# A change to a kernel

A Trainium2 kernel in raw Bass. Each change is traced through the code before it is run; then its result is given, and at the end why.

## The inputs

From the reference program:

~~~python
kernel_name = 'mk_gps_d1_gnn_r32_7830a0'
~~~

The reference program's inputs, by name, type and shape:

~~~text
x: float32 [3125, 256]
src: int32 [53125]
dst: int32 [53125]
edge_type_64: int32 [53125]
L0_gnn_query_emb: float32 [256]
L0_gnn_Wq: float32 [256, 256]
L0_gnn_bq: float32 [256]
L0_gnn_Wk: float32 [256, 256]
L0_gnn_bk: float32 [256]
L0_gnn_Wv: float32 [256, 256]
L0_gnn_bv: float32 [256]
L0_gnn_rel_w: float32 [64, 64]
L0_gnn_Wo: float32 [256, 256]
L0_gnn_bo: float32 [256]
L0_gnn_gamma: float32 [256]
L0_gnn_beta: float32 [256]
L0_mix_Wq: float32 [256, 256]
L0_mix_Wkv: float32 [512, 256]
L0_mix_Wproj: float32 [256, 256]
L0_mix_bproj: float32 [256]
L0_ffn_gate_w: float32 [256, 8]
L0_ffn_gate_b: float32 [8]
L0_ffn_W1: float32 [8, 256, 512]
L0_ffn_b1: float32 [8, 512]
L0_ffn_W2: float32 [8, 512, 256]
L0_ffn_b2: float32 [8, 256]
~~~

## The kernel

This version passes the check below. Parts that the changes do not touch are left out, as marked.

~~~python
from contextlib import ExitStack
import concourse.bass as bass
from concourse import mybir
F32 = mybir.dt.float32
BF16 = mybir.dt.bfloat16
I32 = mybir.dt.int32
ALU = mybir.AluOpType
ACT = mybir.ActivationFunctionType
AX = mybir.AxisListType
P = 128
N = 3125
C = 256
NT = (N + P - 1) // P
E_REAL = 53125
ET = (E_REAL + P - 1) // P
H, D = 4, 64
NREL = 64
MD = 32
NS = ET + NT - 1
SC = 4
SP_ = NS // SC
G = 4
NG = NS // G
# ... lines 24 to 29 stand in the diff
LAST = N - (NT - 1) * P
HC = HID // P
W1C = 2 * HID + HC
SLOTS = 128
# ... lines 34 to 38 left out
assert SC * SP_ == NS and NG * G == NS and NG % UN == 0 and UN % RG == 0 and RV == UN and UN % 2 == 0
class Seq:
    def __init__(self, eng, sem, base=0, per=None):
        self.eng, self.sem, self.base, self.n, self.per = eng, sem, base, 0, per
# ... lines 43 to 48 left out
def wait(eng, sem, count):
    if isinstance(count, int) and count <= 0:
        return
    eng.wait_ge(sem, count)
# ... lines 53 to 58 left out
def phase_project(nc, sem, T, d):
    s_ld, s_bias, s_id, s_one, s_v, s_sq, s_a, s_p = (sem("pj_" + n) for n in
# ... lines 61 to 65 left out
    X, W, WQM, rstd, nmr = T["X"], T["W"], T["WQM"], T["rstd"], T["nmr"]
# ... lines 67 to 69 left out
    XT_ = NT // XQ
    s_x = [sem(f"pj_x{c}") for c in range(XQ)]
    with nc.Block() as block:
        @block.sync
        def _(sp):
# ... lines 75 to 78 left out
            for j, n in enumerate(("g_Wq", "g_Wk", "g_Wv")):
                sp.dma_start(W[:, :, j * C:(j + 1) * C], d[n].rearrange("(k p) n -> p k n", p=P)).then_inc(s_ld, 16)
            sp.dma_start(W[:, :, 3 * C:5 * C], d["m_WkvT"].rearrange("(k p) n -> p k n", p=P)).then_inc(s_ld, 16)
            sp.dma_start(WQM[:, :, :], d["m_WqT"].rearrange("(k p) n -> p k n", p=P)).then_inc(s_ld, 16)
            for j, n in enumerate(("g_bq", "g_bk", "g_bv")):
                sp.dma_start(T["brow"][0:1, j * C:(j + 1) * C], d[n].rearrange("(a n) -> a n", a=1)).then_inc(s_ld, 16)
            for k in range(2):
                sp.dma_start(T["qe"][:, k:k + 1], d["g_query"][k * P:(k + 1) * P].rearrange("(p a) -> p a", a=1)).then_inc(s_ld, 16)
            for c in range(1, XQ):
                load_x(c)
            def store(i, h):
                sp.wait_ge(s_kvb, 2 * i + 2)
                sp.dma_start(d["ktab"][i * P:(i + 1) * P, :], kvb[:, h, 0:C]).then_inc(s_kv[h], 16)
                sp.dma_start(d["vtab"][i * P:(i + 1) * P, :], kvb[:, h, C:2 * C]).then_inc(s_kv[h], 16)
# ... lines 93 to 113 left out
        def _(v):
# ... lines 115 to 122 left out
            v.tensor_scalar(T["ident"][:, :], T["iota_f"][:, :], T["iota_p"][:, 0:1], None, ALU.is_equal).then_inc(s_one, 1)
# ... lines 124 to 128 left out
            def statistics(c):
                t0, t1 = c * XT_, (c + 1) * XT_
# ... lines 131 to 155 left out
            def evacuate(i, h):
# ... lines 157 to 164 left out
                v.scalar_tensor_tensor(out=T["QT"][:, :, i * P:(i + 1) * P], in0=ps_n[:, h, 2, C:2 * C].rearrange("p (a c) -> p a c", a=2),
                                       scalar=0.0, in1=ex[:, h, C:2 * C].rearrange("p (a c) -> p a c", a=2), op0=ALU.max, op1=ALU.add).then_inc(s_v, 1)
                wait(v, s_ctx, i - 1)
                v.scalar_tensor_tensor(out=kb[:, h, :], in0=ps_n[:, h, 1, C:2 * C], scalar=0.0, in1=ex[:, h, 0:C], op0=ALU.max,
                                       op1=ALU.add).then_inc(s_v, 1)
                q.n += 2
                v.wait_ge(s_v, q.n)
# ... lines 172 to 182 left out
            v.tensor_copy(T["CTX"][:, :, :], ps_c[:, :, :]).then_inc(s_v, 1)
        @block.scalar
        def _(a):
            def deviation(c):
                a.wait_ge(s_sq, c + 3)
                r = rstd[:, c * XT_:(c + 1) * XT_]
                a.activation(r, r, ACT.Sqrt).then_inc(s_a, 1)
            def copy_turned(i, h):
                a.wait_ge(s_t, i + 1)
                wait(a, s_mm, i)
                a.copy(xnT[:, h, :, :], ps_t[:, :, :]).then_inc(s_tc, 1)
            def parts(i, h):
                a.wait_ge(s_mm, i + 2)
                wait(a, s_k, i - 1)
                a.activation(ex[:, h, 0:C], ps_n[:, h, 1, C:2 * C], ACT.Relu, scale=-1.0).then_inc(s_r, 1)
                a.activation(ex[:, h, C:2 * C], ps_n[:, h, 2, C:2 * C], ACT.Relu, scale=-1.0).then_inc(s_r, 1)
                wait(a, s_ctx, i - 1)
                a.copy(vb[:, h, :, 0:P], ps_n[:, h, 2, 0:C].rearrange("p (a c) -> p a c", a=2)).then_inc(s_vb, 1)
# ... lines 201 to 212 left out
        def _(pe):
            pe.wait_ge(s_one, 3)
            pe.wait_ge(s_ld, 160)
            pe.wait_ge(s_sq, 2)
# ... lines 217 to 223 left out
            def turn(i, h):
                pe.wait_ge(s_xn, i + 1)
                wait(pe, s_tc, i)
                pe.transpose(ps_t[:, 0, :], xnb[:, i % 3, 0:P], T["ident"][:, :])
                pe.transpose(ps_t[:, 1, :], xnb[:, i % 3, P:C], T["ident"][:, :]).then_inc(s_t, 1)
            def project(i, h):
                pe.wait_ge(s_tc, i + 1)
                wait(pe, s_k, i - 1)
                wait(pe, s_vb, i - 1)
# ... lines 233 to 247 left out
            turn(0, 0)
            for i in range(NT):
                if i + 1 < NT:
                    turn(i + 1, (i + 1) % 2)
                project(i, i % 2)
                if i:
                    context(i - 1, (i - 1) % 2)
            context(NT - 1, (NT - 1) % 2)
# ... lines 256 to 267 stand in the diff
    with nc.Block() as block:
        @block.sync
        def _(sp):
            sp.dma_start(T["last_i"][0:1, :], d["edges"][:, P - 1:P].rearrange("t a -> a t"), allow_slow_non_contiguous=True).then_inc(s_ld, 16)
            sp.dma_start(T["WP"][:, :, :], d["m_WprojT"].rearrange("(k p) n -> p k n", p=P)).then_inc(s_wp, 16)
            sp.wait_ge(s_rdy, 2)
            for c in range(SC):
                sp.dma_start(d["dl_rows"][c * SP_:(c + 1) * SP_, :], rows[0:SP_, 0, c, :]).then_inc(s_st, 16)
                sp.dma_start(d["ty_rows"][c * SP_:(c + 1) * SP_, :], rows[0:SP_, 1, c, :]).then_inc(s_st, 16)
            sp.wait_ge(s_st, 2 * SC * 16)
        @block.gpsimd
        def _(pool):
            pool.iota(T["t_i"][0:1, :], [[1, ET]], base=0, channel_multiplier=0).then_inc(s_io, 1)
            pool.iota(T["s_i"][:, :], [[SP_, SC]], base=0, channel_multiplier=1).then_inc(s_io, 1)
            pool.iota(T["bd_o"][:, :], [[0, P]], base=0, channel_multiplier=1).then_inc(s_li, 1)
# ... lines 283 to 289 stand in the diff
            v.wait_ge(s_li, 2)
            ql(v.tensor_scalar(T["bd_o"][:, :], T["bd_o"][:, :], 5, None, ALU.logical_shift_right))
            ql(v.tensor_scalar(T["bd_e"][:, :], T["bd_e"][:, :], 5, None, ALU.logical_shift_right))
            ql(v.tensor_tensor(T["BD"][:, :], T["bd_o"][:, :], T["bd_e"][:, :], ALU.is_equal))
            for a in range(2):
                ql(v.tensor_scalar(T["KS"][:, a, :], T["BD"][:, ::MD], T["CTX"][:, a, P:P + 1], None, ALU.mult))
                v.tensor_tensor(T["CB"][:, a, :], T["CTX"][:, a, 0:P], T["BD"][:, :], ALU.mult).then_inc(s_cb, 1)
            v.wait_ge(s_ld, 16)
            v.wait_ge(s_io, 2)
# ... lines 299 to 302 left out
            v.tensor_tensor(T["st"][0:1, 1:ET], T["st"][0:1, 1:ET], T["hi"][0:1, 0:ET - 1], ALU.add).then_inc(s_rdy, 1)
            q(v.tensor_copy(T["s_f"][:, :], T["s_i"][:, :]))
            v.wait_ge(s_pe, 1)
            for c in range(SC):
                q(v.tensor_scalar(T["junk"][:, :], T["ps_a"][:, 0:ET], T["s_f"][:, c:c + 1], None, ALU.is_le, ALU.add,
# ... lines 308 to 310 left out
            v.tensor_copy(T["tI"][:, :], T["cnt"][:, :]).then_inc(s_cp, 1)
            q(v.tensor_scalar(T["b128"][:, :], T["bS"][:, :], float(P), None, ALU.mult))
            v.wait_ge(s_pe, 2)
            q(v.tensor_scalar(T["qRow"][0:1, :], T["ps_a"][0:1, 0:NS], float(3 * C), None, ALU.mult))
# ... lines 315 to 321 stand in the diff
                q(v.tensor_scalar(DL[0:R, c, :], DL[0:R, c, :], T["b128"][0:R, c:c + 1], -1.0, ALU.subtract, ALU.max))
                q(v.tensor_scalar(DL[0:R, c, :], DL[0:R, c, :], float(P), None, ALU.min))
                q(v.tensor_scalar(T["valid"][0:R, c, :], DL[0:R, c, :], 0.0, None, ALU.is_ge))
                q(v.tensor_scalar(T["junk"][0:R, 0:P], DL[0:R, c, :], float(P), None, ALU.is_lt))
                q(v.tensor_tensor(T["valid"][0:R, c, :], T["valid"][0:R, c, :], T["junk"][0:R, 0:P], ALU.mult))
                for nb, pen in ((1, "penf"), (2, "penb")):
                    q(v.tensor_tensor(T[pen][0:R, c, :], EI[0:R, c, 0:P], EI[0:R, c, nb * P:(nb + 1) * P], ALU.not_equal))
# ... lines 329 to 331 left out
                q(v.tensor_copy(T["srow"][0:R, c, :], EI[0:R, c, 3 * P:4 * P]))
                q(v.tensor_copy(rows[0:R, 1, c, :], EI[0:R, c, 4 * P:5 * P]))
                q(v.tensor_copy(rows[0:R, 0, c, :], DL[0:R, c, :]))
            v.engine_nop().then_inc(s_rdy, 1)
            rd = T["rd"]
            v.wait_ge(s_nd, 1)
# ... lines 338 to 344 stand in the diff
                v.tensor_tensor(QT[:, a, n0:n0 + w], QT[:, a, n0:n0 + w], T["ps_d"][:, j % 2, 0:w], ALU.mult).then_inc(s_ra, 1)
            v.wait_ge(s_mp, 2)
            v.tensor_copy(T["M"][:, :, :], T["ps_m2"][:, :].rearrange("p (a c) -> p a c", a=2)).then_inc(s_m, 1)
# ... lines 348 to 357 stand in the diff
            pe.matmul(T["ps_a"][:, 0:ET], T["onesr"][0:1, :], T["st"][0:1, :], start=True, stop=True).then_inc(s_pe, 1)
            pe.wait_ge(s_cb, 2)
            for a in range(2):
                m = pe.transpose(T["ps_m2"][:, a * P:(a + 1) * P], T["CB"][:, a, :], T["ident"][:, :])
            m.then_inc(s_mp, 1)
            pe.wait_ge(s_v, 12)
            for c in range(SC):
                m = pe.transpose(T["ps_a"][0:1, c * SP_:(c + 1) * SP_], T["bS"][0:SP_, c:c + 1], T["ident"][0:SP_, 0:SP_])
            m.then_inc(s_pe, 1)
# ... lines 367 to 370 left out
            m.then_inc(s_nd, 1)
            pe.wait_ge(s_wp, 16)
            pe.wait_ge(s_ct, 1)
            for a in range(2):
                m = pe.matmul(T["ps_m2"][:, a * C:(a + 1) * C], T["CT"][:, a, :], T["WP"][:, a, :], start=True, stop=True)
            m.then_inc(s_mp, 1)
            pe.wait_ge(s_rdy, 2)
            for c in range(SC):
                pe.transpose(T["ps_a"][:, c * SP_:(c + 1) * SP_], T["srow"][0:SP_, c, :], T["ident"][0:SP_, 0:SP_])
                m = pe.transpose(T["ps_b"][:, c * SP_:(c + 1) * SP_], DL[0:SP_, c, :], T["ident"][0:SP_, 0:SP_])
            m.then_inc(s_pe, 1)
            for j, (a, n0, w) in enumerate(CH):
# ... lines 383 to 389 stand in the diff
        body(0, u)
    with eng.Fori(1, NG // UN, 1) as j:
        for u in range(UN):
            body(j, u)
def landed(ring, j, u):
    return 16 * G * (j * (UN // ring) + u // ring + 1)
def feed_group(a, T, ixs, s_ix, s_used, ring, g, u):
    wait(a, s_used, g - ring + 1)
    a.copy(ixs[:, u % ring, :], T["SRC"][:, bass.ds(g * G, G)]).then_inc(s_ix, 1)
def gather_group(pool, table, ixs, rows, s_ix, s_g, ring, j, u):
    pool.wait_ge(s_ix, UN * j + u + 1)
    pool.nop(nofuse=True)
    for k in range(G):
        c0 = ((u % ring) * G + k) * C
        pool.indirect_dma_start(rows[:, c0:c0 + C], None, table,
                                bass.IndirectOffsetOnAxis(ap=ixs[:, u % ring, k:k + 1], axis=0)).then_inc(s_g[u % ring], 16)
def gather_rows(pool, table, ixs, rows, s_ix, s_g, ring, first=0):
    for u in range(first, UN):
        gather_group(pool, table, ixs, rows, s_ix, s_g, ring, 0, u)
# ... lines 409 to 419 stand in the diff
            sp.dma_start(T["rel"][:, :], d["g_rel_w"]).then_inc(s_ld, 16)
            def group(j, u):
                g, h = UN * j + u, u % 2
                wait(sp, s_oh, 2 * g - 2)
                sp.dma_start(T["dlb"][:, h, :], d["dl_rows"][bass.ds(g * G, G), :].rearrange("s e -> (s e)").unsqueeze(0).broadcast_to([P, G * P])).then_inc(s_bc[h], 16)
                sp.dma_start(T["tyb"][:, h, :], d["ty_rows"][bass.ds(g * G, G), :].rearrange("s e -> (s e)").unsqueeze(0).broadcast_to([NREL, G * P])).then_inc(s_bc[h], 16)
# ... lines 426 to 435 stand in the diff
            def group(j, u):
                g, h = UN * j + u, u % 2
                pe.wait_ge(s_oh, 2 * g + 2)
                wait(pe, s_pr, g - 1)
                at = load_values(nc, mybir.EngineType.PE, T["qRow"][0:1, bass.ds(g * G, G)], (NT - 1) * 3 * C)
                for k in range(G):
                    for n in range(3):
                        pe.matmul(T["ps_qe"][:, h, k, :], T["PT"][:, h, k * P:(k + 1) * P], T["Q3"][:, bass.ds(at[k] + n * C, C)],
                                  start=(n == 0), stop=(n == 2))
                    for n in range(3):
                        m = pe.matmul(T["ps_u"][:, h, k, :], T["OT"][:, h, k * P:(k + 1) * P], T["rel3"][:, n, :],
                                      start=(n == 0), stop=(n == 2))
                m.then_inc(s_q, 1)
            each_group(pe, group)
        @block.vector
        def _(v):
            v.wait_ge(s_ld, 16)
            q = Seq(v, s_rel)
            q(v.tensor_scalar(T["rel"][:, :], T["rel"][:, :], 0.2, None, ALU.mult))
            q(v.tensor_copy(T["rel3"][:, 0, :], T["rel"][:, :]))
            q(v.tensor_tensor(T["rel"][:, :], T["rel"][:, :], T["rel3"][:, 0, :], ALU.subtract))
            q(v.tensor_copy(T["rel3"][:, 1, :], T["rel"][:, :]))
            q(v.tensor_tensor(T["rel"][:, :], T["rel"][:, :], T["rel3"][:, 1, :], ALU.subtract))
            q(v.tensor_copy(T["rel3"][:, 2, :], T["rel"][:, :]))
            def onehots(j, u):
                g, h = UN * j + u, u % 2
                v.wait_ge(s_bc[h], 32 * (j * (UN // 2) + u // 2 + 1))
                wait(v, s_q, g - 1)
                v.tensor_scalar(T["PT"][:, h, :], T["dlb"][:, h, :], T["iota_p"][:, 0:1], None, ALU.is_equal).then_inc(s_oh, 1)
                v.tensor_scalar(T["OT"][:, h, :], T["tyb"][:, h, :], T["iota_p"][0:NREL, 0:1], None, ALU.is_equal).then_inc(s_oh, 1)
            def modify(j, u):
                g, h = UN * j + u, u % 2
                v.wait_ge(s_g[u % RG], landed(RG, j, u))
                v.wait_ge(s_q, g + 1)
                wait(v, s_done, g - 1)
                KG = T["KG"][:, (u % RG) * G * C:(u % RG + 1) * G * C]
                v.tensor_tensor(T["KU"][:, h, :].rearrange("p (s h d) -> p s h d", s=G, h=H), KG.rearrange("p (s h d) -> p s h d", s=G, h=H),
                                T["ps_u"][:, h, :, :].unsqueeze(2).broadcast_to([P, G, H, D]), ALU.add).then_inc(s_ku, 1)
            def multiply(j, u):
                g, h = UN * j + u, u % 2
                v.wait_ge(s_ku, g + 1)
                v.tensor_tensor(T["KU"][:, h, :], T["KU"][:, h, :], T["ps_qe"][:, h, :, :].rearrange("p s c -> p (s c)"), ALU.mult).then_inc(s_pr, 1)
            def reduce(j, u):
                g, h = UN * j + u, u % 2
                v.wait_ge(s_pr, g + 1)
                v.tensor_reduce(T["S"][:, bass.ds(g * G * H, G * H)], T["KU"][:, h, :].rearrange("p (x d) -> p x d", d=D), AX.X, ALU.add).then_inc(s_done, 1)
# ... lines 482 to 505 left out
def phase_softmax_weights(nc, sem, T, d, s_ix, s_g):
    s_v, s_pe, s_in, s_lr, s_e, s_c, s_x, s_ev = (sem("sm_" + n) for n in
# ... lines 508 to 516 left out
    with nc.Block() as block:
        @block.tensor
        def _(pe):
# ... lines 520 to 522 left out
            m.then_inc(s_pe, 1)
# ... lines 524 to 550 left out
        def _(v):
# ... lines 552 to 556 left out
            def direction(w, src, out, pen, edge, end, order):
# ... lines 558 to 570 left out
                else:
                    q(v.tensor_tensor_scan(E4[0:H, ::-1], T["E2"][0:H, 1, ::-1], T["E2"][0:H, 0, ::-1], -BIG, ALU.add, ALU.max))
                    q(v.memset(CR[0:H, NS - 1:NS], -BIG))
                    v.tensor_copy(CR[0:H, 0:NS - 1], E4[0:H, 1:NS]).then_inc(s_c, 1)
                v.wait_ge(s_pe, w + 2)
# ... lines 576 to 582 left out
            v.wait_ge(s_pe, 4)
            for c in range(SC):
                q(v.tensor_copy(S4[:, c, :, :], T["ps_s"][:, c, :].rearrange("p (h s) -> p h s", h=H)[:, :, 0:R]))
def phase_aggregate(nc, sem, T, d, s_ix, s_g):
    s_oh, s_w, s_wc, s_o, s_acc = (sem("ag_" + n) for n in ("onehots", "weighted", "weights", "products", "added"))
    A = C + H
    WV = T["WV"]
    with nc.Block() as block:
        @block.scalar
        def _(a):
            def group(j, u, more=True):
                g, h = UN * j + u, u % 2
                wait(a, s_o, (g - 1) * G)
                a.copy(WV[:, h, :, C:A], T["S"][:, bass.ds(g * G * H, G * H)].rearrange("p (k h) -> p k h", h=H)).then_inc(s_wc, 1)
                if more:
                    feed_group(a, T, T["ixv"], s_ix, s_w, RV, g + RV, u)
# ... lines 599 to 609 left out
        def _(pe):
            def group(j, u):
                g, h = UN * j + u, u % 2
                pe.wait_ge(s_oh, (g + 1) * G)
                pe.wait_ge(s_w, g + 1)
                pe.wait_ge(s_wc, g + 1)
                wait(pe, s_acc, (g - 1) * G)
                for k in range(G):
                    pe.matmul(T["ps_o"][:, h * G + k, 0:A], T["PM"][:, h, k, :], WV[:, h, k, :], start=True, stop=True).then_inc(s_o, 1)
            each_group(pe, group)
        @block.vector
        def _(v):
            def blocks(j, u):
                return load_values(nc, mybir.EngineType.DVE, T["aRow"][0:1, bass.ds((UN * j + u) * G, G)], (NT - 1) * A)
            def add(j, u, k, at):
                g, h = UN * j + u, u % 2
                v.wait_ge(s_o, g * G + k + 1)
                if k or u or not isinstance(j, int):
                    v.wait_ge(s_acc, g * G + k)
                acc = T["ACC"][:, bass.ds(at, A)]
                v.tensor_tensor(acc, acc, T["ps_o"][:, h * G + k, 0:A], ALU.add).then_inc(s_acc, 1)
            def weigh(j, u, before=None):
                g, h = UN * j + u, u % 2
                wait(v, s_o, (g - 1) * G)
                at = blocks(*before) if before else None
                for k in range(G):
                    v.tensor_scalar(T["PM"][:, h, k, :], T["iota_f"][:, :], T["DC"][:, bass.ds(g * G + k, 1)], None, ALU.is_equal).then_inc(s_oh, 1)
                    if before:
                        add(*before, k, at[k])
                v.wait_ge(s_g[u % RV], landed(RV, j, u))
                v.tensor_tensor(WV[:, h, :, 0:C].rearrange("p k (x d) -> p k x d", d=D),
                                T["VG"][:, (u % RV) * G * C:(u % RV + 1) * G * C].rearrange("p (k x d) -> p k x d", d=D, x=H),
                                T["S"][:, bass.ds(g * G * H, G * H)].rearrange("p (k x) -> p k x", x=H).unsqueeze(3).broadcast_to([P, G, H, D]), ALU.mult).then_inc(s_w, 1)
# ... lines 643 to 655 left out
def phase_combine(nc, sem, T, d):
    s_ld, s_i, s_v, s_a, s_t, s_tc, s_pr, s_q, s_sq, s_rc, s_xf, s_ms, s_xn, s_pb, s_yn, s_yg, s_xt = (sem("cb_" + n) for n in
        ("loads", "iota", "vector", "deviation",
         "turned", "turned_copied", "products", "mixed", "variance", "inverse_deviation", "normed",
         "messages", "first_normed", "biases_added", "second_normed", "scaled", "rows_stored"))
    A = C + H
    CT_ = 5
    NC_ = NT // CT_
# ... lines 664 to 674 stand in the diff
    acc3 = ACC[:, :].rearrange("p (t a) -> p t a", a=A)
    def chunk(t, c):
        return t[:, c * CT_:(c + 1) * CT_, :]
    def over_chunk(row):
        return row.unsqueeze(1).broadcast_to([P, CT_, C])
# ... lines 680 to 685 stand in the diff
                sp.dma_start(T["bias2"][:, j, :], d[n].rearrange("(a n) -> a n", a=1).broadcast_to([P, C])).then_inc(s_ld, 16)
# ... lines 687 to 693 stand in the diff
                sp.dma_start(d["xtab"][c * CT_ * P:(c + 1) * CT_ * P, :].rearrange("(t p) c -> p t c", p=P), chunk(Y, c)).then_inc(s_xt, 16)
            sp.wait_ge(s_xt, 16 * NC_)
        @block.gpsimd
        def _(pool):
            pool.iota(T["rank_i"][:, :], [[-1, NEXP]], base=NEXP, channel_multiplier=0).then_inc(s_i, 1)
            pool.wait_ge(s_ld, 16 * 7)
            pool.tensor_tensor(T["bias2"][:, 1, :], T["bias2"][:, 1, :], T["beta"][:, :], ALU.add).then_inc(s_i, 1)
            pool.wait_ge(s_i, 2)
            def biases(c):
                pool.wait_ge(s_xn, (c + 1) * CT_)
                pool.tensor_tensor(chunk(Y, c), chunk(Y, c), over_chunk(T["bias2"][:, 0, :]), ALU.add).then_inc(s_pb, 1)
                pool.tensor_tensor(chunk(X, c), chunk(X, c), over_chunk(T["bias2"][:, 1, :]), ALU.add).then_inc(s_pb, 1)
            biases(0)
            biases(1)
            for c in range(NC_):
                if c + 2 < NC_:
                    biases(c + 2)
                pool.wait_ge(s_yn, (c + 1) * CT_)
                pool.tensor_tensor(chunk(Y, c), chunk(Y, c), over_chunk(T["gamma"][:, :]), ALU.mult).then_inc(s_yg, 1)
        @block.vector
        def _(v):
# ... lines 715 to 721 left out
            def messages(c):
# ... lines 723 to 727 left out
                v.wait_ge(s_vt[c], 16)
# ... lines 729 to 731 left out
            def head(i):
                v.wait_ge(s_pr, place["head", i] + 1)
                v.wait_ge(s_pb, 2 * (i // CT_) + 2)
                v.tensor_tensor(Y[:, i, :], Y[:, i, :], ps_y[:, i % 3, 0:C], ALU.add).then_inc(s_v, 1)
                v.tensor_tensor(X[:, i, :], X[:, i, :], ps_y[:, i % 3, C:2 * C], ALU.add).then_inc(s_q, 1)
                q.n += 1
                v.wait_ge(s_v, q.n)
# ... lines 739 to 753 stand in the diff
                v.tensor_scalar(nmr[:, t0:t1], nmr[:, t0:t1], -1.0, None, ALU.mult).then_inc(s_rc, 1)
            def residual(c):
                v.wait_ge(s_yg, c + 1)
                v.wait_ge(s_q, (c + 1) * CT_)
                q(v.tensor_tensor(chunk(X, c), chunk(X, c), chunk(Y, c), ALU.add))
                for t in tiles(c):
                    v.bn_stats(T["stats2"][:, t, :], X[:, t, :]).then_inc(s_v, 1)
                q.n += CT_
            def second_norm(c):
                v.wait_ge(s_rc, len(norms))
# ... lines 764 to 783 stand in the diff
            q(v.tensor_tensor(LG[:, :, :], T["ps_s2"][:, 0:NT * NEXP].rearrange("p (t e) -> p t e", e=NEXP),
                              T["gb"][:, :].unsqueeze(1).broadcast_to([P, NT, NEXP]), ALU.add))
            q(v.tensor_reduce(mx[:, :], LG[:, :, :], AX.X, ALU.max))
            v.tensor_tensor(LG[:, :, :], LG[:, :, :], b3(mx), ALU.subtract).then_inc(s_sq, 1)
            v.wait_ge(s_a, len(norms) + 1)
# ... lines 789 to 801 left out
        def _(a):
            def first_norm(c):
                for i in tiles(c):
                    a.activation(Y[:, i, :], X[:, i, :], ACT.Identity, scale=rstd[:, i:i + 1], bias=nmr[:, i:i + 1]).then_inc(s_xn, 1)
            def turned(item):
                n = place[item]
                a.wait_ge(s_t, n + 1)
                wait(a, s_pr, n - 1)
                a.copy(mT[:, n % 2, :, :], ps_t2[:, n % 2, 0:C].rearrange("p (k n) -> p k n", k=2)).then_inc(s_tc, 1)
            norms = []
            def deviation(c):
                norms.append(c)
                a.wait_ge(s_sq, len(norms))
                r = rstd[:, c * CT_:(c + 1) * CT_]
                a.activation(r, r, ACT.Sqrt).then_inc(s_a, 1)
            def scale_rows(i):
# ... lines 818 to 836 stand in the diff
        def _(pe):
            pe.wait_ge(s_ld, 16 * 7)
            def turn(n):
                stage, i = order[n]
                if stage == "head":
                    pe.wait_ge(s_ms, i // CT_ + 1)
                    rows = acc3[:, i, 0:C]
                else:
                    pe.wait_ge(s_xf, i + 1)
                    rows = Y[:, i, :]
                wait(pe, s_tc, n - 1)
                for k in range(2):
                    m = pe.transpose(ps_t2[:, n % 2, k * P:(k + 1) * P], rows[:, k * P:(k + 1) * P], T["ident"][:, :])
                m.then_inc(s_t, 1)
            turn(0)
            for n, (stage, i) in enumerate(order):
                if n + 1 < len(order):
                    turn(n + 1)
                pe.wait_ge(s_tc, n + 1)
                if stage == "head":
                    wait(pe, s_q, i - 2)
                    for k in range(2):
                        pe.matmul(ps_y[:, i % 3, 0:C], mT[:, n % 2, k, :], T["Wo"][:, k, :], start=(k == 0), stop=(k == 1))
                    for k in range(2):
                        m = pe.matmul(ps_y[:, i % 3, C:2 * C], QT[:, k, i * P:(i + 1) * P], T["M"][:, k, :], start=(k == 0), stop=(k == 1))
                else:
                    for k in range(2):
                        m = pe.matmul(T["ps_s2"][:, i * NEXP:(i + 1) * NEXP], mT[:, n % 2, k, :], T["GW"][:, k, :],
                                      start=(k == 0), stop=(k == 1))
                m.then_inc(s_pr, 1)
def phase_route(nc, sem, T, d):
    s_ld, s_i, s_v, s_m, s_pe, s_oh, s_mm, s_inv, s_hi, s_ohh = (sem("rt_" + n) for n in
        ("loads", "iota", "vector", "chosen", "counts", "onehots", "placed", "slots", "rows_of_slots", "row_onehots"))
    s_w = sem("rt_weights")
    SEL, M, TE, INC, posf = (T[n] for n in ("SEL", "Msel", "TE", "INC", "posf"))
    NA = 2 * NT
    NB = NSLOT // P
    ps_m, ps_inv = T["ps_m"], T["ps_inv"]
    with nc.Block() as block:
        @block.sync
        def _(sp):
            for e in range(NEXP):
# ... lines 879 to 883 left out
                sp.dma_start(T["B2"][:, e * C:(e + 1) * C], d["f_b2"][e:e + 1, :].broadcast_to([P, C])).then_inc(s_w, 16)
            sp.wait_ge(s_w, 64 * NEXP)
        @block.gpsimd
        def _(pool):
# ... lines 888 to 891 left out
            for a in range(NA):
                wait(pool, s_mm, a - 3)
                pool.tensor_scalar(T["OHh"][:, a % 4, :], T["iota_f"][:, 0:NB], T["hi_f"][:, a:a + 1], None, ALU.is_equal).then_inc(s_ohh, 1)
        @block.vector
        def _(v):
# ... lines 897 to 904 left out
            v.tensor_tensor(M[:, :, :], M[:, :, :], T["real"][:, :].unsqueeze(2).broadcast_to([P, NT, NEXP]), ALU.mult).then_inc(s_m, 1)
            q(v.memset(T["keep"][:, :, :], 1.0))
            q(v.memset(T["keep"][:, :, 0:1], 0.0))
            v.wait_ge(s_pe, 1)
# ... lines 909 to 938 left out
            for a in range(NA):
                wait(v, s_mm, a - 3)
                v.tensor_scalar(T["OHl"][:, a % 4, :], T["iota_f"][:, :], T["lo_f"][:, a:a + 1], T["asg"][:, a:a + 1], ALU.is_equal,
                                ALU.mult).then_inc(s_oh, 1)
# ... lines 943 to 945 left out
            vv, t1 = T["vv"][:, :], T["t1"][:, :]
# ... lines 947 to 969 left out
def phase_experts(nc, sem, T, d):
# ... lines 971 to 988 left out
    with nc.Block() as block:
# ... lines 990 to 1045 left out
        def _(pe):
            def turn(j, u):
                g = UE * j + u
                pe.wait_ge(s_gx[u], (j + 1) * 16 * HB)
                wait(pe, s_xt, g - 1)
                for w in range(HB):
                    for k in range(2):
                        c0 = (u * HB + w) * C + k * P
                        m = pe.transpose(T["ps_x"][:, u % 2, k * SLOTS + w * P:k * SLOTS + (w + 1) * P], XG[:, c0:c0 + P], T["ident"][:, :])
                m.then_inc(s_t, 1)
# ... lines 1056 to 1084 left out
        def _(v):
            def turned(j, u):
                g = UE * j + u
                v.wait_ge(s_t, g + 1)
                wait(v, s_h, (g - 1) * HC)
                v.tensor_copy(XT[:, u % 2, :, :], T["ps_x"][:, u % 2, 0:2 * SLOTS].rearrange("p (k n) -> p k n", k=2)).then_inc(s_xt, 1)
            def tile(j, u, more):
# ... lines 1092 to 1095 left out
                wait(v, s_sc[u], j * 16 * HB)
                for w in range(HB):
                    v.wait_ge(s_y, g * HB + w + 1)
                    v.tensor_tensor(YG[:, (u * HB + w) * C:(u * HB + w + 1) * C], T["ps_y2"][:, (u % YB) * HB + w, 0:C], T["B2"][:, bass.ds(at, C)], ALU.add).then_inc(s_ye, 1)
# ... lines 1100 to 1102 left out
def phase_finish(nc, sem, T, d):
    s_y = [sem(f"fi_rows{c}") for c in range(5)]
    s_a, s_o = sem("fi_added"), sem("fi_stored")
    X, YF = T["X"], T["YF"]
    CT_ = NT // 5
    with nc.Block() as block:
        @block.sync
        def _(sp):
            for c in range(5):
                for r in range(2):
                    r0, full = (r * NT + c * CT_) * P, min(CT_, N // P - c * CT_)
                    sp.dma_start(YF[:, r, c * CT_:c * CT_ + full, :], d["ytab"][r0:r0 + full * P, :].rearrange("(t p) c -> p t c", p=P)).then_inc(s_y[c], 16)
# ... lines 1115 to 1117 left out
            for c in range(5):
                sp.wait_ge(s_a, (c + 1) * CT_ * 2)
                full = min(CT_, N // P - c * CT_)
                sp.dma_start(d["out"][c * CT_ * P:(c * CT_ + full) * P, :].rearrange("(t p) c -> p t c", p=P), X[:, c * CT_:c * CT_ + full, :]).then_inc(s_o, 16)
# ... lines 1122 to 1124 left out
        def _(v):
            for c in range(5):
                v.wait_ge(s_y[c], 64 if c == 4 else 32)
                for r in range(2):
                    for t in range(c * CT_, (c + 1) * CT_):
                        if r:
                            v.wait_ge(s_a, c * CT_ * 2 + t - c * CT_ + 1)
# ... lines 1132 to 1136 left out
def build(nc, d, dbg=None):
    d["ktab"] = nc.dram_tensor("ktab", (NT * P, C), F32).ap()
    d["vtab"] = nc.dram_tensor("vtab", (NT * P, C), F32).ap()
# ... lines 1140 to 1143 left out
    with ExitStack() as ctx:
        def sem(name):
            return ctx.enter_context(nc.semaphore(name))
        T = {}
        def sbuf(stack, spec):
            for n, (shape, dt) in spec.items():
                T[n] = stack.enter_context(nc.sbuf_tensor(n, list(shape), dt))
# ... lines 1151 to 1159 left out
        with ExitStack() as gnn:
            sbuf(gnn, {"SRC": ((P, NS), I32), "DC": ((P, NS), F32), "qRow": ((1, NS), I32), "aRow": ((1, NS), I32), "penf": ((P, SC, P), F32),
                       "penb": ((P, SC, P), F32), "valid": ((P, SC, P), F32), "S": ((P, NS * H), F32)})
            keys = ExitStack()
            sbuf(keys, {"Q3": ((P, NT * 3 * C), BF16)})
            with ExitStack() as ph:
                sbuf(ph, {"W": ((P, 2, 5 * C), F32), "WQM": ((P, 2, C), F32), "brow": ((1, 3 * C), F32), "qe": ((P, 2), F32),
                          "qbc": ((P, 2, P), F32), "bias": ((P, 3 * C), F32), "stats": ((P, NT, 6), F32), "qf": ((P, 2, C), F32), "mv": ((P, NT, 2), F32),
                          "xnb": ((P, 3, C), F32), "xnT": ((P, 2, 2, P), F32), "kvb": ((P, 2, 2 * C), F32),
                          "ex": ((P, 2, 2 * C), F32), "kb": ((P, 2, C), F32), "vb": ((P, 2, 2, P + 1), F32), "mask": ((P, NT), F32),
# ... lines 1170 to 1191 stand in the diff
            with ExitStack() as ph:
                sbuf(ph, {"ST": ((P, SC * H, P), F32), "SX": ((P, SC * H, P), F32), "F": ((P, SC * H, P), F32),
                          "penL": ((P, SC * H, P), F32), "LR": ((P, 2, SC * H), F32), "rp": ((P, SC), F32),
                          "E2": ((H, 2, NS), F32), "E4": ((H, NS), F32), "CR": ((H, NS), F32), "inj": ((P, SC * H), F32)})
                psum(ph, {"ps_s": ((P, SC, 512), F32), "ps_e": ((P, 2, 512), F32), "ps_c2": ((P, SC * H), F32)})
                phase_softmax_weights(nc, sem, T, d, s_ix, s_g)
            with ExitStack() as ph:
                sbuf(ph, {"WV": ((P, 2, G, C + H), F32), "PM": ((P, 2, G, P), F32)})
                psum(ph, {"ps_o": ((P, 2 * G, 512), F32)})
                phase_aggregate(nc, sem, T, d, s_ix, s_g)
# ... lines 1202 to 1276 left out
~~~

## The check

Each version is built for the chip and then run in the instruction-level simulator with its race detector on. The run must end, and the outputs must be finite and agree with the reference within bounds. A version can fail by a data race, a semaphore race, a deadlock, NaN or inf, wrong values, a read of memory that it has not written, or a refusal by the build. The simulator fills memory that was never written with NaN and refuses most reads of bytes that still belong to an earlier tile.

## Change 1, to the kernel above

~~~diff
--- before.py
+++ after.py
@@ -24,6 +24,7 @@
 UN = 10
 RG = 5
 RV = 10
+RK = 2
 BIG = 1.0e30
 EPS = 1.0e-5
 NEXP, HID = 8, 512
@@ -256,12 +257,13 @@
             for a in range(2):
                 m = pe.matmul(ps_c[:, a, :], T["zero"][:, 0:P], T["zero"][:, 0:P + 1], start=False, stop=True, skip_group_check=True)
             m.then_inc(s_ctx, 1)
-def phase_steps(nc, sem, T, d):
-    s_ld, s_v, s_io, s_pe, s_cp, s_g, s_st, s_rdy, s_tr, s_ev = (sem("st_" + n) for n in
+def phase_steps(nc, sem, T, d, s_ix, s_g):
+    s_ld, s_v, s_io, s_pe, s_cp, s_eg, s_st, s_rdy, s_tr, s_ev = (sem("st_" + n) for n in
         ("loads", "vector", "iota", "products", "copied", "gathered", "stored", "ready", "transposed", "evac"))
     s_wp, s_lv, s_li, s_cb, s_mp, s_ct, s_m, s_nd, s_ra, s_rs = (sem("la_" + n) for n in
         ("weights", "vector", "iota", "context", "context_products", "context_turned", "mix_matrix", "denominators", "scaled",
          "divisors_spread"))
+    s_src = sem("st_sources")
     EI, rows, DL, QT = T["EI"], T["rows"], T["DL"], T["QT"]
     MH = C // MD
     CH = [(a, n0, min(512, NT * P - n0)) for n0 in range(0, NT * P, 512) for a in range(2)]
@@ -283,7 +285,9 @@
             pool.iota(T["bd_e"][:, :], [[1, P]], base=0, channel_multiplier=0).then_inc(s_li, 1)
             pool.wait_ge(s_cp, 1)
             for c in range(SC):
-                pool.indirect_dma_start(EI[0:SP_, c, :], None, d["edges"], bass.IndirectOffsetOnAxis(ap=T["tI"][0:SP_, c:c + 1], axis=0)).then_inc(s_g, 16)
+                pool.indirect_dma_start(EI[0:SP_, c, :], None, d["edges"], bass.IndirectOffsetOnAxis(ap=T["tI"][0:SP_, c:c + 1], axis=0)).then_inc(s_eg, 16)
+            for u in range(RK):
+                gather_group(pool, d["ktab"], T["ixs"], T["KG"], s_ix, s_g, RG, 0, u)
         @block.vector
         def _(v):
             q, ql = Seq(v, s_v), Seq(v, s_lv)
@@ -315,7 +319,7 @@
             q(v.tensor_scalar(T["aRow"][0:1, :], T["ps_a"][0:1, 0:NS], float(C + H), None, ALU.mult))
             v.wait_ge(s_mp, 1)
             v.tensor_copy(T["CT"][:, :, :], T["ps_m2"][:, 0:2 * P].rearrange("p (a c) -> p a c", a=2)).then_inc(s_ct, 1)
-            v.wait_ge(s_g, 16 * SC)
+            v.wait_ge(s_eg, 16 * SC)
             R = SP_
             for c in range(SC):
                 q(v.tensor_copy(DL[0:R, c, :], EI[0:R, c, 0:P]))
@@ -338,7 +342,7 @@
             ql(v.tensor_scalar(rd[:, :], T["ps_d"][:, 1, 0:NT * MH], 1e-6, None, ALU.max))
             v.reciprocal(rd[:, :], rd[:, :]).then_inc(s_ra, 1)
             v.wait_ge(s_pe, 3)
-            q(v.tensor_copy(T["SRC"][:, :], T["ps_a"][:, 0:NS]))
+            v.tensor_copy(T["SRC"][:, :], T["ps_a"][:, 0:NS]).then_inc(s_src, 1)
             q(v.tensor_copy(T["DC"][:, :], T["ps_b"][:, 0:NS]))
             for j, (a, n0, w) in enumerate(CH):
                 v.wait_ge(s_nd, j + 2)
@@ -348,10 +352,18 @@
         @block.scalar
         def _(a):
             a.wait_ge(s_ra, 1)
-            for t in range(0, NT, 4):
-                n = min(4, NT - t)
-                a.copy(T["RS"][:, t:t + n, :].rearrange("p t (h d) -> p (t h) d", d=MD),
-                       T["rd"][:, t * MH:(t + n) * MH].unsqueeze(2).broadcast_to([P, n * MH, MD])).then_inc(s_rs, 1)
+            def spread_divisors(n):
+                t0, t1 = 4 * n, min(4 * n + 4, NT)
+                wait(a, s_nd, 2 * (n - 1) + 1 if n >= 2 else 0)
+                a.copy(T["RS"][:, n % 2, 0:t1 - t0, :].rearrange("p t (h d) -> p (t h) d", d=MD),
+                       T["rd"][:, t0 * MH:t1 * MH].unsqueeze(2).broadcast_to([P, (t1 - t0) * MH, MD])).then_inc(s_rs, 1)
+            spread_divisors(0)
+            spread_divisors(1)
+            a.wait_ge(s_src, 1)
+            for u in range(RK):
+                feed_group(a, T, T["ixs"], s_ix, None, RG, u, u)
+            for n in range(2, len(CH) // 2):
+                spread_divisors(n)
         @block.tensor
         def _(pe):
             pe.wait_ge(s_rdy, 1)
@@ -383,7 +395,7 @@
                 pe.wait_ge(s_rs, j // 2 + 1)
                 pe.wait_ge(s_ra, max(j, 1))
                 for t in range(w // P):
-                    m = pe.transpose(T["ps_d"][:, j % 2, t * P:(t + 1) * P], T["RS"][:, n0 // P + t, a * P:(a + 1) * P], T["ident"][:, :])
+                    m = pe.transpose(T["ps_d"][:, j % 2, t * P:(t + 1) * P], T["RS"][:, n0 // (4 * P) % 2, t, a * P:(a + 1) * P], T["ident"][:, :])
                 m.then_inc(s_nd, 1)
 def each_group(eng, body):
     for u in range(UN):
@@ -409,11 +421,10 @@
     with pool.Fori(1, NG // UN, 1) as j:
         for u in range(UN):
             gather_group(pool, table, ixs, rows, s_ix, s_g, ring, j, u)
-def phase_scores(nc, sem, T, d):
+def phase_scores(nc, sem, T, d, s_ix, s_g):
     s_bc = [sem(f"sc_rows{h}") for h in range(2)]
-    s_g = [sem(f"sc_gathered{h}") for h in range(RG)]
-    s_ix, s_oh, s_q, s_ku, s_pr, s_done, s_ld, s_rel = (sem("sc_" + n) for n in
-        ("indices", "onehots", "products", "modified", "multiplied", "reduced", "loads", "relations"))
+    s_oh, s_q, s_ku, s_pr, s_done, s_ld, s_rel = (sem("sc_" + n) for n in
+        ("onehots", "products", "modified", "multiplied", "reduced", "loads", "relations"))
     with nc.Block() as block:
         @block.sync
         def _(sp):
@@ -426,10 +437,13 @@
             each_group(sp, group)
         @block.scalar
         def _(a):
-            each_group(a, lambda j, u: feed_group(a, T, T["ixs"], s_ix, s_ku, RG, UN * j + u, u))
+            def group(j, u):
+                if not isinstance(j, int) or u >= RK:
+                    feed_group(a, T, T["ixs"], s_ix, s_ku, RG, UN * j + u, u)
+            each_group(a, group)
         @block.gpsimd
         def _(pool):
-            gather_rows(pool, d["ktab"], T["ixs"], T["KG"], s_ix, s_g, RG)
+            gather_rows(pool, d["ktab"], T["ixs"], T["KG"], s_ix, s_g, RG, RK)
         @block.tensor
         def _(pe):
             pe.wait_ge(s_rel, 6)
@@ -664,11 +678,7 @@
     s_vt = [sem(f"cb_v_rows{c}") for c in range(NC_)]
     def tiles(c):
         return range(c * CT_, (c + 1) * CT_)
-    order = []
-    for c in range(NC_ + 3):
-        for k in range(CT_):
-            order += [("head", c * CT_ + k)] if c < NC_ else []
-            order += [("gate", (c - 3) * CT_ + k)] if c >= 3 else []
+    order = [(stage, i) for stage in ("head", "gate") for i in range(NT)]
     place = {item: n for n, item in enumerate(order)}
     X, rstd, nmr, QT, ACC, Y, VB = (T[n] for n in ("X", "rstd", "nmr", "QT", "ACC", "Y", "VB"))
     ps_t2, ps_y, mT = T["ps_t2"], T["ps_y"], T["mT"]
@@ -680,6 +690,8 @@
     with nc.Block() as block:
         @block.sync
         def _(sp):
+            for c in range(1):
+                sp.dma_start(chunk(VB, c), d["vtab"][c * CT_ * P:(c + 1) * CT_ * P, :].rearrange("(t p) c -> p t c", p=P)).then_inc(s_vt[c], 16)
             for n in ("gamma", "beta"):
                 sp.dma_start(T[n][:, :], d["g_" + n].rearrange("(a n) -> a n", a=1).broadcast_to([P, C])).then_inc(s_ld, 16)
             for j, n in enumerate(("g_bo", "m_bproj")):
@@ -687,7 +699,7 @@
             sp.dma_start(T["Wo"][:, :, :], d["g_Wo"].rearrange("(k p) n -> p k n", p=P)).then_inc(s_ld, 16)
             sp.dma_start(T["GW"][:, :, :], d["f_gate_w"].rearrange("(k p) n -> p k n", p=P)).then_inc(s_ld, 16)
             sp.dma_start(T["gb"][:, :], d["f_gate_b"].rearrange("(a n) -> a n", a=1).broadcast_to([P, NEXP])).then_inc(s_ld, 16)
-            for c in range(NC_):
+            for c in range(1, NC_):
                 sp.dma_start(chunk(VB, c), d["vtab"][c * CT_ * P:(c + 1) * CT_ * P, :].rearrange("(t p) c -> p t c", p=P)).then_inc(s_vt[c], 16)
             for c in range(NC_):
                 sp.wait_ge(s_xf, (c + 1) * CT_)
@@ -739,15 +751,16 @@
                 v.bn_stats(T["stats2"][:, i, :], Y[:, i, :]).then_inc(s_v, 1)
                 q.n += 1
             norms = []
+            def variance(c):
+                v.wait_ge(s_v, q.n)
+                for t in tiles(c):
+                    v.bn_aggr(T["mv2"][:, t, :], T["stats2"][:, t, :]).then_inc(s_v, 1)
+                q.n += CT_
+                v.wait_ge(s_v, q.n)
+                v.tensor_scalar(rstd[:, c * CT_:(c + 1) * CT_], T["mv2"][:, c * CT_:(c + 1) * CT_, 1], EPS, None, ALU.add).then_inc(s_sq, 1)
             def inverse_deviation(c):
                 t0, t1 = c * CT_, (c + 1) * CT_
                 norms.append(c)
-                v.wait_ge(s_v, q.n)
-                for t in range(t0, t1):
-                    v.bn_aggr(T["mv2"][:, t, :], T["stats2"][:, t, :]).then_inc(s_v, 1)
-                q.n += CT_
-                v.wait_ge(s_v, q.n)
-                v.tensor_scalar(rstd[:, t0:t1], T["mv2"][:, t0:t1, 1], EPS, None, ALU.add).then_inc(s_sq, 1)
                 v.wait_ge(s_a, len(norms))
                 q(v.reciprocal(rstd[:, t0:t1], rstd[:, t0:t1]))
                 q(v.tensor_tensor(nmr[:, t0:t1], T["mv2"][:, t0:t1, 0], rstd[:, t0:t1], ALU.mult))
@@ -764,20 +777,24 @@
                 for i in tiles(c):
                     v.tensor_scalar(Y[:, i, :], X[:, i, :], rstd[:, i:i + 1], nmr[:, i:i + 1], ALU.mult, ALU.add).then_inc(s_xf, 1)
             messages(0)
-            for c in range(NC_ + 2):
+            for c in range(NC_):
                 for k in range(CT_):
-                    if c < NC_:
-                        head(c * CT_ + k)
-                    if k == 0 and 0 <= c - 1 < NC_:
-                        inverse_deviation(c - 1)
+                    head(c * CT_ + k)
+                    if k == 0 and c >= 1:
+                        variance(c - 1)
                     if k == 1 and c + 1 < NC_:
                         messages(c + 1)
-                    if k == 2 and 0 <= c - 2 < NC_:
-                        residual(c - 2)
-                    if k == 3 and 0 <= c - 2 < NC_:
-                        inverse_deviation(c - 2)
-                    if k == 4 and 0 <= c - 2 < NC_:
-                        second_norm(c - 2)
+                    if k == 3 and c >= 1:
+                        inverse_deviation(c - 1)
+            variance(NC_ - 1)
+            inverse_deviation(NC_ - 1)
+            for c in range(NC_ + 1):
+                if c < NC_:
+                    residual(c)
+                    variance(c)
+                if c >= 1:
+                    inverse_deviation(c - 1)
+                    second_norm(c - 1)
             v.wait_ge(s_pr, 2 * NT)
             LG, mx, eq = T["LG"], T["mx"], T["eq"]
             b3 = lambda t: t[:, :].unsqueeze(2).broadcast_to([P, NT, NEXP])
@@ -818,19 +835,25 @@
                 a.activation(Y[:, i, :], Y[:, i, :], ACT.Identity, scale=rstd[:, i:i + 1], bias=nmr[:, i:i + 1]).then_inc(s_yn, 1)
             for c in range(NC_):
                 first_norm(c)
-            for c in range(NC_ + 3):
+            def first_scaling(c):
+                a.wait_ge(s_rc, len(norms))
+                for i in tiles(c):
+                    scale_rows(i)
+            for c in range(NC_):
                 for k in range(CT_):
-                    if c < NC_:
-                        turned(("head", c * CT_ + k))
-                    if 0 <= c - 1 < NC_:
-                        if k == 0:
-                            deviation(c - 1)
-                            a.wait_ge(s_rc, len(norms))
-                        scale_rows((c - 1) * CT_ + k)
-                    if k == 3 and 0 <= c - 2 < NC_:
-                        deviation(c - 2)
-                    if c >= 3:
-                        turned(("gate", (c - 3) * CT_ + k))
+                    turned(("head", c * CT_ + k))
+                    if k == 2 and c >= 1:
+                        deviation(c - 1)
+                if c >= 1:
+                    first_scaling(c - 1)
+            deviation(NC_ - 1)
+            first_scaling(NC_ - 1)
+            for c in range(NC_ + 1):
+                if c < NC_:
+                    deviation(c)
+                if c >= 1:
+                    for i in tiles(c - 1):
+                        turned(("gate", i))
             a.wait_ge(s_sq, len(norms) + 1)
             a.activation(T["LG"][:, :, :], T["LG"][:, :, :], ACT.Exp).then_inc(s_a, 1)
         @block.tensor
@@ -1170,22 +1193,24 @@
                           "iota_i": ((P, P), I32), "iota_pi": ((P, 1), I32), "node_i": ((P, NT), I32)})
                 psum(ph, {"ps_n": ((P, 2, 3, 512), F32), "ps_t": ((P, 2, P), F32), "ps_c": ((P, 2, P + 1), F32)})
                 phase_project(nc, sem, T, d)
+            sbuf(keys, {"KG": ((P, RG * G * C), F32), "ixs": ((P, RG, G), I32)})
+            s_ix, s_g = sem("sc_indices"), [sem(f"sc_gathered{h}") for h in range(RG)]
             with ExitStack() as ph:
                 sbuf(ph, {"last_i": ((1, ET), I32), "t_i": ((1, ET), I32), "hi": ((1, ET), F32), "st": ((1, ET), F32),
                           "s_i": ((P, SC), I32), "s_f": ((P, SC), F32), "junk": ((P, ET), F32), "cnt": ((P, SC), F32),
                           "bS": ((P, SC), F32), "b128": ((P, SC), F32), "tI": ((P, SC), I32), "EI": ((P, SC, 5 * P), I32),
                           "DL": ((P, SC, P), F32), "rows": ((P, 2, SC, P), BF16), "srow": ((P, SC, P), F32)})
                 sbuf(ph, {"WP": ((P, 2, C), F32), "bd_o": ((P, P), I32), "bd_e": ((P, P), I32), "BD": ((P, P), F32), "KS": ((P, 2, P // MD), F32),
-                          "CB": ((P, 2, P), F32), "CT": ((P, 2, P), F32), "rd": ((P, NT * C // MD), F32), "RS": ((P, NT, C), F32)})
+                          "CB": ((P, 2, P), F32), "CT": ((P, 2, P), F32), "rd": ((P, NT * C // MD), F32), "RS": ((P, 2, 4, C), F32)})
                 psum(ph, {"ps_a": ((P, 512), F32), "ps_b": ((P, 512), F32), "ps_m2": ((P, 2 * C), F32), "ps_d": ((P, 2, 512), F32)})
-                phase_steps(nc, sem, T, d)
+                phase_steps(nc, sem, T, d, s_ix, s_g)
             with ExitStack() as ph:
-                sbuf(ph, {"dlb": ((P, 2, G * P), BF16), "tyb": ((NREL, 2, G * P), BF16), "ixs": ((P, RG, G), I32),
-                          "KG": ((P, RG * G * C), F32), "PT": ((P, 2, G * P), BF16), "OT": ((NREL, 2, G * P), BF16), "rel3": ((NREL, 3, D), BF16),
+                sbuf(ph, {"dlb": ((P, 2, G * P), BF16), "tyb": ((NREL, 2, G * P), BF16),
+                          "PT": ((P, 2, G * P), BF16), "OT": ((NREL, 2, G * P), BF16), "rel3": ((NREL, 3, D), BF16),
                           "rel": ((NREL, D), F32), "KU": ((P, 2, G * C), F32)})
                 psum(ph, {"ps_qe": ((P, 2, G, C), F32), "ps_u": ((P, 2, G, 2 * D), F32)})
                 T["ps_u"] = T["ps_u"][:, :, :, 0:D]
-                phase_scores(nc, sem, T, d)
+                phase_scores(nc, sem, T, d, s_ix, s_g)
             keys.close()
             sbuf(gnn, {"VG": ((P, RV * G * C), F32), "ixv": ((P, RV, G), I32)})
             s_ix, s_g = sem("ag_indices"), [sem(f"ag_gathered{h}") for h in range(RV)]
~~~

### Trace

1. The diff, in order.
- Constant `RK = 2`.
- `phase_steps` takes `s_ix, s_g`. The edge-gather semaphore becomes `s_eg`, and `s_src` is new.
- Pool issues two `ktab` groups into `KG` in the steps phase.
- Vector waits on `s_eg`. The `SRC` copy increments `s_src` instead of `s_v`.
- Scalar writes `RS` in 2 slots of 4 tiles, with `s_nd` waits, and feeds `ixs` for u=0,1. PE reads `RS` by slot.
- `phase_scores` skips groups 0 and 1 on scalar and pool.
- Combine: `order` becomes all heads, then all gates. The load of `VB` chunk 0 moves first. `variance` is split from `inverse_deviation`. The vector and scalar loops are rewritten.
- Build: `KG` and `ixs` move to `keys`, and `RS` shrinks.

2. Sizes. NT=25, ET=416, NS=440, SP_=110, NG=110. `CH` covers n0=0,512,...,3072 with a=0,1: 14 entries, j=2n+a, so n=0..6.

3. Is an `RS` slot overwritten early? The denominators bring `s_nd` to 1, and entry j brings it to j+2. Slot n%2 was last read by entries 2n-4 and 2n-3, so the needed value is 2n-1. The code waits `2 * (n - 1) + 1`: n=2 gives 3 (after j=1), n=3 gives 5 (after j=3), n=6 gives 11 (after j=9). PE reads slot `n0 // (4 * P) % 2`: n0=512 gives 1, n0=3072 gives 6%2=0. It waits `s_rs` at `j // 2 + 1`. For n=6, t0=24 and t1=25, one tile, and w=128 reads one. The ring is exact.

4. Can the scalar engine block on `s_src` in a cycle? It needs vector past `s_pe` 3. PE sends that after `s_rdy` 2, before the chunk loop. Vector reaches `s_rdy` 2 after `s_eg` 64, and pool issues those edge gathers before `gather_group`. Chunks j=0..3 have `RS` 0 and 1 already filled, and nothing ahead of `SRC` needs more. There is no cycle here.

5. Does removing one `s_v` increment break a count? `pe.wait_ge(s_v, 12)` must be met before `s_pe` 2, hence before the `SRC` copy. `Seq` counts its own calls, and the `SRC` copy is no longer one of them. The `DC` copy reads `ps_b` and touches nothing of `SRC`. The counts hold.

6. Early gathers. `feed_group` with g=0,1 and `s_used=None` calls `wait` with counts -4 and -3, which returns before touching `None`. `ixs` slots 0 and 1 are written after `s_src`. Pool waits `s_ix` at 1, then 2, and increments `s_g[0]` and `s_g[1]` by 64 each. In scores, scalar skips only integer j with u<2, so u=2 brings `s_ix` to 3. Pool starts at `first=2`. `landed(5,0,0)`=64 and `landed(5,0,5)`=128 match. Group 5 reuses slot 0 after `s_ku` 1. `KG` and `ixs` live in `keys` until `keys.close()`, so the in-flight writes stay within their own tensors. The wait for the `ktab` stores is in lines left out.

7. Space in steps. `KG` adds 20480 and `ixs` 80; `RS` goes from 25600 to 8192. The net is +3152 bytes. The printed tensors total 118640 bytes per partition; the outer ones are left out, so no full total can be formed. Growth is small against roughly 94 KB left for the outer set. Nothing printed points to an overflow.

8. Combine, heads on PE. `order[0..24]` are heads 0..24 and `order[25..49]` are gates 0..24. The PE loop calls `turn(n + 1)` before it runs item n's matmuls. Trip n=0: `turn(1)` waits `s_ms` 1, then head 0 runs and `s_pr`=1. Trip n=4: `turn(5)` waits `s_ms` 2. Vector gives that in `messages(1)` at c=0, k=1, after head 1, whose `s_pr` 2 is already out. These trips pass.

9. What happens at the boundary, n=24? PE has finished item 23, so `s_pr`=24. It now calls `turn(25)`, which is ("gate", 0), and issues `pe.wait_ge(s_xf, i + 1)`, that is `s_xf` ≥ 1. The matmuls of head 24, whose `m.then_inc(s_pr, 1)` would make 25, stand behind this wait in PE's instruction stream. Who raises `s_xf`? The printed increment is `v.tensor_scalar(Y[:, i, :], X[:, i, :], ...).then_inc(s_xf, 1)` in `second_norm`. Its first call is now in the second vector loop at c=1, after the whole first loop.

10. The first vector loop ends with c=4, k=4: `head(24)`, which issues `v.wait_ge(s_pr, place["head", i] + 1)` = 25. So vector waits for PE's 25th `s_pr`, and PE waits for vector's first `s_xf`. Could a reorder save it? The Trainium skill allows TensorE only to pull weight loads ahead, with matmuls in program order. An instruction behind a semaphore wait in the sequencer stream does not pass it. The cycle holds on every schedule.

11. Did the old order avoid this? The old item 16 was gate 0, turned just before head 15's matmuls. The old vector ran `second_norm(0)` at c=2, k=4, after head 14, whose `s_pr` was out. It had slack; the new order has none.

12. The rest of combine. `variance(0)` at c=1, k=0 precedes scalar's `deviation(0)`, after turned head 7. `inverse_deviation(0)` comes after head 8 and waits `s_a` 1. `first_scaling(0)` follows turned head 9 and waits `s_rc` 1. In the second half, `residual(0)` waits `s_yg` 1, and that follows `s_yn` 5, so rewriting `rstd` comes after its readers. The `VB` chunk 0 load keeps its own semaphore `s_vt[0]`. `s_ld` still totals 7 loads. No second fault appears.

13. Weighing. The steps and scores changes close by counts. The first fault met is the certain circular wait in combine: PE at `s_xf` ≥ 1 inside `turn(25)`, vector at `s_pr` ≥ 25 inside `head(24)`, with scalar, pool and sync then stalled behind them. The forecast is a deadlock.

Verdict before the run: it deadlocks (chance of passing: 2 in 100).

### Result

The version deadlocked.

~~~text
DeadlockException: Deadlock detected!
simulate(): machine quiescent with 14 timeline(s) still parked — deadlock:
  Core 0: DVE waits for PE, PE waits for DVE.
  The program has branches, so an instruction said to be still to come may never run.
  Core 0: DVE is stuck at I-7900 (EventSemaphore, just before kernel.py:747): cb_products (Sem194) is 24 and must be >= 25. PE I-8583 (Matmult, kernel.py:884) would add 1, but comes 7 instructions after I-8575, where PE is stuck; 25 more instructions would add to 
~~~

## Trying a fix

Steps 9 and 10 found it: the message's DVE wait, `cb_products` 24 against 25, is `head(24)`; PE is parked in `turn(25)`. Only the head-to-gate boundary needs that turn issued after head 24's matmuls. The message is cut after "would add to".

~~~diff
--- before.py
+++ after.py
@@ -874,5 +874,5 @@
             turn(0)
             for n, (stage, i) in enumerate(order):
-                if n + 1 < len(order):
+                if n + 1 < len(order) and n + 1 != NT:
                     turn(n + 1)
                 pe.wait_ge(s_tc, n + 1)
@@ -888,4 +888,6 @@
                                       start=(k == 0), stop=(k == 1))
                 m.then_inc(s_pr, 1)
+                if n + 1 == NT:
+                    turn(n + 1)
 def phase_route(nc, sem, T, d):
     s_ld, s_i, s_v, s_m, s_pe, s_oh, s_mm, s_inv, s_hi, s_ohh = (sem("rt_" + n) for n in
~~~

Head 24 now raises `s_pr` to 25 before PE waits for `s_xf`, so vector leaves its first loop. Every item is still turned once, in order, and all counts stay. At later chunk borders vector needs no `s_pr` until 50, and scalar runs `deviation(c)` before turning chunk c-1, so no second cycle shows. The remaining risk is a race that the deadlock hid, perhaps resting on left-out lines; a pass is likely. Chance of passing: 90 in 100.

The patched version passed the check.

The run confirms the forecast: the patched version passed the check, though it was not run on a chip. The patch cures the fault and adds no more order than needed. It gives up the early issue of `turn(25)`, an overlap that this order could not have had, since `s_xf` rises only after `head(24)`. The change stays whole. The two hunks were run together, so neither is proven alone. The check needed no other place mended.

## Why change 1 failed

The rule comes from the code: a wait must not precede, on its own engine, the increment that its producer depends on. The old interleaving kept to it, because gate 0's `turn` needed only work behind heads already multiplied. The Trainium skill's tensor-engine page lets only weight loads move ahead, with matmuls in program order, so a chip would hang as well (not run).

The trace in hindsight. The trace's forecast was right, and steps 9 and 10 decided it. Step 11 makes a false statement, "It had slack". At `turn(16)` in the old order PE had finished items 0 to 14, so `s_pr` was 15, and `head(14)`, which precedes `second_norm(0)`, needs exactly 15: the margin was zero. The patched version's pass settles, as far as the check goes, the doubts of steps 6 and 7 that rested on left-out lines, the `ktab` store wait and the space total, and bears out the counts of steps 3 to 5 and 12.

To carry over. When a work order is regrouped under a loop that prefetches one item ahead, test the prefetch at the group boundary: its wait must not need a result that depends on an increment, the current item's or a later one's, that the same engine has still to issue.
